# A change to a kernel

A Trainium2 kernel in raw Bass. Each change is traced through the code before it is run; then its result is given, and at the end why.

## The inputs

From the reference program:

~~~python
kernel_name = 'mk_decoder_preln_d1_seqx_r4_f8b758'
~~~

The reference program's inputs, by name, type and shape:

~~~text
x: float32 [16, 128, 256]
ctx_512: float32 [16, 128, 128]
L0_attn_w_qkv: float32 [3072, 256]
L0_attn_w_proj: float32 [256, 1024]
L0_attn_b_proj: float32 [256]
L0_xattn_Wq: float32 [256, 1024]
L0_xattn_Wk: float32 [128, 1024]
L0_xattn_Wv: float32 [128, 1024]
L0_xattn_Wo: float32 [1024, 256]
L0_xattn_bo: float32 [256]
L0_ffn_wi_w: float32 [1024, 256]
L0_ffn_wo_w: float32 [256, 1024]
L0_ffn_lora_As: float32 [8, 16, 256]
L0_ffn_lora_Bs: float32 [8, 1024, 16]
L0_ffn_top_k_indices: int32 [2]
L0_ffn_top_k_values: float32 [2]
~~~

## The kernel

This version passes the check below. Parts that the changes do not touch are left out, as marked.

~~~python
import numpy as np
import concourse.bass as bass
from concourse import mybir
from concourse.alu_op_type import AluOpType as ALU
F32 = mybir.dt.float32
F32R = mybir.dt.float32r
BF16 = mybir.dt.bfloat16
I16 = mybir.dt.int16
I32 = mybir.dt.int32
ACT = mybir.ActivationFunctionType
AX = mybir.AxisListType.X
P = 128
B, NT, D = 16, 128, 256
H, DH = 16, 64
E = H * DH
F = 1024
CTX = 128
RANK = 16
GB = 4
G = B // GB
TOK = GB * NT
KD = D // P
NP = H // 2
NF = F // P
NQ = 4
STEP = 256
QW = E // NQ
# ... lines 28 to 31 left out
def sbuf_map(nc):
    state = {"at": (nc.sbuf_base + 63) // 64 * 64}
    def place(name, shape, dtype, at=None):
        nbytes = int(np.prod(shape[1:])) * mybir.dt.size(dtype)
        nbytes = (nbytes + 31) // 32 * 32
        if at is None:
            at = state["at"]
            state["at"] = at + nbytes
        return nc.alloc_sbuf_tensor_at(name, list(shape), dtype, offset=at), at, at + nbytes
    return place, state
BLOCKS = 3 * NP
LAG = 3
def build(nc, x, ctxT, wqk, wv, wp, b_proj, wB, bo, wiT, wdT, lora_A, lora_AT, lora_BT, top_i, top_v, out):
    place, mem = sbuf_map(nc)
    def sb(name, shape, dtype, at=None):
        return place(name, shape, dtype, at)[0]
    x_sb = sb("x_sb", [P, B, D], F32)
    region_a = mem["at"]
    wqk_hi = sb("wqk_hi", [P, NP, KD, 2, P], F32R)
    wqk_lo, wqk_at, _ = place("wqk_lo", [P, NP, KD, 2, P], F32R)
    wv_hi = sb("wv_hi", [P, NQ, KD, QW], F32R)
    wv_lo, wv_at, _ = place("wv_lo", [P, NQ, KD, QW], F32R)
    region_p = mem["at"]
# ... lines 55 to 66 stand in the diff
    xnT_lo = sb("xnT_lo", [P, KD, TOK], F32R)
    v_sb = sb("v_sb", [P, GB, E], F32)
    q_sb = sb("q_sb", [P, 2, TOK], F32)
    k_sb = sb("k_sb", [P, 2, TOK], F32)
    e_sb = sb("e_sb", [P, 2, 8, NT], F32)
    p_int, p_at, _ = place("p_int", [P, 2, 8, NT], I16)
    s_sgn, s_at, _ = place("s_sgn", [P, 2, TOK], BF16)
    la0_raw, _, nxt = place("la0_raw", [96, D], F32, at=p_at)
    la0, _, nxt = place("la0", [96, D], F32R, at=nxt)
    o_sgn = sb("o_sgn", [P, TOK], BF16)
    aT_sb = sb("aT_sb", [P, 8, NT], F32)
    oT_hi = sb("oT_hi", [P, TOK], F32R)
    oT_lo = sb("oT_lo", [P, TOK], F32R)
    sgn = sb("sgn", [P, 2, TOK], BF16)
    ri = sb("ri", [P, 2, TOK], I16)
    near = sb("near", [P, TOK], F32)
    si = sb("si", [P, 2, TOK], I16)
    oi = sb("oi", [P, TOK], I16)
    zi = sb("zi", [P, 2, TOK], I16)
    ident = sb("ident", [P, P], F32)
    ident_b = sb("ident_b", [P, P], BF16)
    bias_a = sb("bias_a", [P, D], F32)
    bn_st = sb("bn_st", [P, GB, 6], F32)
    mv = sb("mv", [P, GB, 2], F32)
    veps = sb("veps", [P, GB], F32)
    rstd = sb("rstd", [P, GB], F32)
    mhalf = sb("mhalf", [P, GB], F32)
    sums = sb("sums", [P, 8], F32)
    rsum = sb("rsum", [P, 2, 8], F32)
    rsc = sb("rsc", [P, 2, 8], F32)
    neg_max = sb("neg_max", [P, 8], F32)
    bias_b = sb("bias_b", [P, D], F32)
# ... lines 99 to 111 stand in the diff
    wd_hi, wd_lo, wd_raw = (w[:, 2:4, :].rearrange("p a (f d) -> p (a f) d", d=D) for w in (cw_hi, cw_lo, cw_raw))
    lb1T, _, nxt = place("lb1T", [96, F], F32R, at=region_p)
    lb2T, _, nxt = place("lb2T", [96, F], F32R, at=nxt)
    laT_hi, _, nxt = place("laT_hi", [P, KD, P], F32R, at=nxt)
    laT_lo, _, nxt = place("laT_lo", [P, KD, P], F32R, at=nxt)
    lb_raw, _, nxt = place("lb_raw", [96, F], F32, at=nxt)
    la_raw, _, nxt = place("la_raw", [P, KD, 2 * RANK], F32, at=nxt)
    assert nxt <= region_b
    hid0, _, nxt = place("hid0", [P, 2, TOK], F32, at=region_b)
    relu1, _, nxt = place("relu1", [P, TOK], F32, at=nxt)
    hid, _, nxt = place("hid", [P, 2, TOK], F32, at=nxt)
    lowT, _, nxt = place("lowT", [96, TOK], F32R, at=nxt)
    oT2_hi, _, nxt = place("oT2_hi", [P, TOK], F32R, at=nxt)
    oT2_lo, _, nxt = place("oT2_lo", [P, TOK], F32R, at=nxt)
    assert nxt <= region_b + 4 * 4 * E
    tile_hi, tile_lo = (oT2_hi, oT_hi), (oT2_lo, oT_lo)
    assert mem["at"] <= nc.sbuf_usable_end, mem["at"] - nc.sbuf_usable_end
    banks = [nc.alloc_psum_tensor(f"bank{i}", [P, 512], F32) for i in range(8)]
    y_ps = banks[0:2]
    proj_ps = banks[2:4]
    s_ps = banks[4:6]
    t_ps = banks[6]
    o_ps = banks[7]
    one_ps, v_ps = banks[2], banks[3]
    pT_ps = (banks[3], banks[6])
    low_ps = banks[2]
    up_ps = banks[4:8]
    last_ps = banks[0:4]
    def sem(name):
        return nc.alloc_semaphore(name)
    ld_x = [None] + [sem(f"ld_x{g}") for g in range(1, G)]
    ld_x0 = [sem(f"ld_x0_{b}") for b in range(GB)]
    ld_qk = [sem(f"ld_qk{s}") for s in range(NP)]
    ld_v = [sem(f"ld_v{q}") for q in range(NQ)]
    lh_qk = [None] + [sem(f"lh_qk{s}") for s in range(1, NP)]
# ... lines 147 to 158 stand in the diff
    b_z, b_xb, b_x = sem("b_z"), sem("b_xb"), sem("b_x")
    g_la, g_la0, g_lb, cw_done = sem("g_la"), sem("g_la0"), sem("g_lb"), sem("cw_done")
    m_mm, m_sum, m_hi = (sem(n) for n in ("m_mm", "m_sum", "m_hi"))
    c_t, c_thi, c_tlo, c_u, c_u2 = (sem(n) for n in ("c_t", "c_thi", "c_tlo", "c_u", "c_u2"))
    c_g0, c_r1, c_g, c_ghi, c_glo, c_y0, c_dn, c_x = (
        sem(n) for n in ("c_g0", "c_r1", "c_g", "c_ghi", "c_glo", "c_y0", "c_dn", "c_x"))
    c_y, c_xb = sem("c_y"), sem("c_xb")
    g_const, g_rstd = sem("g_const"), sem("g_rstd")
    idb = sem("idb")
    ln_bn, ln_mv, ln_xn, ln_T, ln_hi, ln_lo = (sem(n) for n in ("ln_bn", "ln_mv", "ln_xn", "ln_T", "ln_hi", "ln_lo"))
    g_veps = sem("g_veps")
    a_blk, a_sgn, a_ri, a_fx = sem("a_blk"), sem("a_sgn"), sem("a_ri"), sem("a_fx")
    a_S, a_ssgn, a_si, a_clip, a_e = (sem(n) for n in ("a_S", "a_ssgn", "a_si", "a_clip", "a_e"))
    a_rs, a_rsc, a_p, a_T, a_aT = (sem(n) for n in ("a_rs", "a_rsc", "a_p", "a_T", "a_aT"))
    a_av, a_osgn, a_oi, a_ohi, a_olo, a_pj = (sem(n) for n in ("a_av", "a_osgn", "a_oi", "a_ohi", "a_olo", "a_pj"))
    a_z, a_zn, a_zi, a_zf, a_x = (sem(n) for n in ("a_z", "a_zn", "a_zi", "a_zf", "a_x"))
    g_bias = sem("g_bias")
    def wait(eng, s, value):
        if isinstance(value, int) and value <= 0:
            return
        eng.wait_ge(s, value)
    LOW_ORDER = (("qk", 1), ("qk", 2), ("v", 1), ("qk", 3), ("qk", 4), ("v", 2), ("p", 0), ("qk", 5), ("p", 1),
                 ("qk", 6), ("v", 3), ("p", 2), ("qk", 7), ("p", 3))
    def low_count(kind, i):
        return LOW_ORDER.index((kind, i)) + 1
    def low_part(kind, i):
        if kind == "p":
            return (w[:, 2 * i:2 * i + 2, :].rearrange("p a d -> p (a d)") for w in (wp_raw, wp_hi, wp_lo))
        if kind == "v":
# ... lines 188 to 196 stand in the diff
        @block.sync
        def _(sp):
            def load_x(g):
                sp.dma_start(x_sb[:, g * GB:(g + 1) * GB, :],
                             x[g * GB:(g + 1) * GB].rearrange("b p d -> p b d")).then_inc(ld_x[g], 16)
            for b in range(2):
                sp.dma_start(x_sb[:, b, :], x[b]).then_inc(ld_x0[b], 16)
            sp.dma_start(wqk_raw[:, 0, :, :, :], wqk[:, 0, :, :, :]).then_inc(ld_qk[0], 16)
            sp.wait_ge(ld_qk[0], 16)
            for kind, i in LOW_ORDER:
                if kind == "qk":
                    sp.dma_start(wqk_raw[:, i, :, :, :], wqk[:, i, :, :, :]).then_inc(ld_qk[i], 16)
                elif kind == "v":
                    sp.dma_start(wv_raw[:, i, :, :], wv[:, i, :, :]).then_inc(ld_v[i], 16)
                elif i == 0:
                    sp.dma_start(wp_raw[:, :, :], wp).then_inc(ld_wp, 16)
                if (kind, i) == ("qk", 4):
                    load_x(1)
            sp.dma_start(bias_a[:, :], b_proj.partition_broadcast(P)).then_inc(ld_b, 16)
            for g in range(2, G):
                load_x(g)
            sp.dma_start(bias_b[:, :], bo.partition_broadcast(P)).then_inc(ld_bb, 16)
# ... lines 219 to 249 stand in the diff
                             x_sb[:, 2 * n:2 * n + 2, :]).then_inc(out_done, 16)
            for b in range(0, GB, 2):
                sp.wait_ge(c_xb, b + 1)
                sp.dma_start(out[(G - 1) * GB + b], x_sb[:, (G - 1) * GB + b, :]).then_inc(out_done, 16)
            sp.wait_ge(out_done, 16 * (2 * G - 2 + GB))
        @block.gpsimd
        def _(pool):
            def load_high(kind, i):
                if kind == "v":
                    nc.gpsimd.dma_start(wv_hi[:, i, :, :], wv[:, i, :, :]).then_inc(lh_v[i], 16)
# ... lines 260 to 263 left out
            def minus_high(lo, raw, hi, width):
                for c in range(0, width, STEP):
                    last = nc.gpsimd.tensor_tensor(lo[:, c:c + STEP], raw[:, c:c + STEP], hi[:, c:c + STEP].bitcast(F32),
                                                   ALU.subtract)
                return last
            def make_low(kind, i):
# ... lines 270 to 273 left out
                minus_high(lo, raw, hi, 512).then_inc(w_lo, 1)
# ... lines 275 to 299 left out
            def a_limited(g, j):
# ... lines 301 to 304 left out
                nc.gpsimd.tensor_scalar(near[:, :], raw_b[:, j * TOK:(j + 1) * TOK], 0.5, -0.5, ALU.min,
                                        ALU.max).then_inc(a_zn, 1)
            def a_add_rows(g, j):
# ... lines 308 to 310 left out
                nc.gpsimd.tensor_scalar(raw_b[:, j * TOK:(j + 1) * TOK], zi[:, j, :], LOW, 1.0 / FIX, ALU.max,
# ... lines 312 to 314 left out
                for b in range(2):
                    xx = x_sb[:, bass.ds((g - 1) * GB + 2 * j + b, 1), :].rearrange("p a d -> p (a d)")
                    i = nc.gpsimd.tensor_tensor(xx, xx, raw_b[:, j * TOK + b * D:j * TOK + (b + 1) * D], ALU.add)
                i.then_inc(a_x, 1)
            def a_slot(g, s, first=False, last=False):
# ... lines 320 to 322 left out
                    inv_std(g + 1, scaled=not last)
                if not (first and s == 0):
                    a_weights(NP * g + s - 1, (s - 1) % 2)
                if first and s == 5:
                    pool.wait_ge(ld_b, 16)
                    nc.gpsimd.tensor_scalar(bias_a[:, :], bias_a[:, :], FIX, 0.0, ALU.mult, ALU.add).then_inc(g_bias, 1)
                    pool.wait_ge(g_bias, 1)
                if not first and s == 3:
                    a_limited(g, 0)
                if not first and s == 4:
# ... lines 333 to 344 stand in the diff
            inv_std(0, scaled=True)
            for part in LOW_ORDER[0:6]:
                load_high(*part)
            pool.wait_ge(ln_xn, 1)
            for part in LOW_ORDER[0:3]:
                make_low(*part)
            for part in LOW_ORDER[6:9]:
                load_high(*part)
            pool.wait_ge(a_clip, 2)
            for part in LOW_ORDER[3:5]:
                make_low(*part)
            nc.gpsimd.sem_inc(a_x, 2)
            for s in range(NP):
                a_slot(0, s, first=True)
                if s == 0:
                    for part in LOW_ORDER[9:]:
                        load_high(*part)
                if s < 5:
# ... lines 363 to 369 stand in the diff
                for s in range(NP):
                    a_slot(g, s)
            for s in range(NP):
                a_slot(G - 1, s, last=True)
            a_weights(NP * G - 1, 1)
            def b_weights(n, half):
                wait(pool, b_rs, n + 1)
                wait(pool, b_T, n - 1)
                nc.gpsimd.sem_inc(g_tick, 1)
# ... lines 379 to 381 left out
            def b_add_bias(g, j):
# ... lines 383 to 387 left out
                for b in range(2):
                    xx = x_sb[:, bass.ds(g * GB + 2 * j + b, 1), :].rearrange("p a d -> p (a d)")
                    i = nc.gpsimd.tensor_tensor(xx, xx, bias_b[:, :], ALU.add)
                i.then_inc(b_xb, 1)
            def b_add_rows(g, j):
# ... lines 393 to 395 left out
                for b in range(2):
                    xx = x_sb[:, bass.ds((g - 1) * GB + 2 * j + b, 1), :].rearrange("p a d -> p (a d)")
                    i = nc.gpsimd.tensor_tensor(xx, xx, raw_b[:, j * TOK + b * D:j * TOK + (b + 1) * D], ALU.add)
                i.then_inc(b_x, 1)
            def merged_low(c):
# ... lines 401 to 403 left out
                i = minus_high(lo, raw, hi, TOK)
                if c % 2 == 1:
                    i.then_inc(cw_done, 1)
            def b_slot(g, s, first=False, merging=False):
# ... lines 408 to 417 left out
                if s == 2 and not first and not merging:
                    pool.wait_ge(ld_wd, 16)
                    pool.wait_ge(lh_wd, 16)
                    raw, hi, lo = (w[:, bass.ds(g, 1), :].rearrange("p a f -> p (a f)") for w in (cw_raw, cw_hi, cw_lo))
                    minus_high(lo, raw, hi, F).then_inc(cw_done, 1)
# ... lines 423 to 426 left out
                if merging:
                    if s == 0:
                        pool.wait_ge(ld_lb, 16 * 6)
                        pool.wait_ge(g_lb, 2)
                        nc.gpsimd.tensor_copy(lb1T[:, :], lb_raw[:, :]).then_inc(g_lb, 1)
                    if s == 1:
                        pool.wait_ge(g_lb, 3)
                        pool.wait_ge(b_xb, 4)
                        for c in range(0, F, STEP):
                            i = nc.gpsimd.tensor_tensor(lb1T[64:96, c:c + STEP], lb_raw[64:96, c:c + STEP],
                                                        lb1T[64:96, c:c + STEP].bitcast(F32), ALU.subtract)
# ... lines 438 to 444 left out
            for s in range(NP):
                b_slot(0, s, first=True)
                if s == 0:
                    nc.gpsimd.dma_start(wd_hi[:, :, :], wdT).then_inc(lh_wd, 16)
                if s == 6:
                    pool.wait_ge(ld_la, 32)
                    for j in range(4):
                        i = nc.gpsimd.tensor_copy(laT_hi[:, :, 32 * j:32 * j + 32], la_raw[:, :, :])
                    i.then_inc(g_la, 1)
                    pool.wait_ge(g_la, 1)
                    for j in range(4):
                        i = nc.gpsimd.tensor_tensor(laT_lo[:, :, 32 * j:32 * j + 32], la_raw[:, :, :],
                                                    laT_hi[:, :, 32 * j:32 * j + 32].bitcast(F32), ALU.subtract)
                    i.then_inc(cw_done, 1)
                    pool.wait_ge(ld_la0, 16 * 3)
                    nc.gpsimd.tensor_copy(la0[:, :], la0_raw[:, :]).then_inc(g_la0, 1)
                    pool.wait_ge(g_la0, 2)
                    nc.gpsimd.tensor_tensor(la0[32:64, :], la0_raw[32:64, :], la0[32:64, :].bitcast(F32),
                                            ALU.subtract).then_inc(g_la0, 1)
                    pool.wait_ge(g_la0, 3)
                if s == 3:
                    pool.wait_ge(a_T, NP * G)
                    nc.gpsimd.memset(la0_raw[:, :], 0.0).then_inc(g_la0, 1)
                    nc.gpsimd.memset(lora_sign[:, :], 1.0).then_inc(g_lb, 1)
                    pool.wait_ge(g_lb, 1)
                    for j in range(3):
                        i = nc.gpsimd.memset(lora_sign[32 * j:32 * j + RANK, :], -1.0)
# ... lines 472 to 475 left out
            with pool.Fori(2, G) as g:
# ... lines 477 to 482 left out
            for j in range(2):
                xx = x_sb[:, (G - 1) * GB + 2 * j:(G - 1) * GB + 2 * j + 2, :].rearrange("p a d -> p (a d)")
                nc.gpsimd.tensor_tensor(xx, xx, raw_b[:, j * TOK:(j + 1) * TOK], ALU.add).then_inc(b_x, 1)
# ... lines 486 to 488 left out
        def _(pe):
            def split3(out_, w_pair, m_pair, first, last, **kw):
                (wh, wl), (mh, ml) = w_pair, m_pair
                pe.matmul(out_, wl, mh, start=first, stop=False, **kw)
                pe.matmul(out_, wh, ml, start=False, stop=False, **kw)
                return pe.matmul(out_, wh, mh, start=False, stop=last, **kw)
            pe.wait_ge(g_warm, 1)
            def keep_busy(count):
                for _ in range(count):
# ... lines 498 to 508 left out
            def a_block_free(g, m):
                if m < 2:
                    wait(pe, ln_lo, 2 * g + 1 + m)
                else:
                    wait(pe, a_ri, BLOCKS * g + m - 1)
            def a_block(g, m, weights):
                a_block_free(g, m)
                for kt in range(KD):
                    if m == 0 and kt == 1:
                        wait(pe, ln_lo, 2 * g + 2)
                    last = split3(proj_ps[m % 2][:, :], [w[:, kt, :] for w in weights],
                                  [t[:, kt, :] for t in (xnT_hi, xnT_lo)], kt == 0, kt == KD - 1)
                last.then_inc(a_blk, 1)
            def a_rows(g, s):
                m = 3 * s + 2
                a_block_free(g, m)
                for i in range(2):
                    b = 2 * (s % 2) + i
                    for kt in range(KD):
                        last = split3(proj_ps[m % 2][:, i * QW:(i + 1) * QW],
                                      [t[:, kt, b * P:(b + 1) * P] for t in (xnT_hi, xnT_lo)],
                                      [w[:, s // 2, kt, :] for w in (wv_hi, wv_lo)], i == 0 and kt == 0, kt == KD - 1,
                                      skip_group_check=True)
# ... lines 532 to 549 left out
            def project_out(n, p, ready, done, weights, y_free, batches=range(GB)):
# ... lines 551 to 553 left out
                for b in batches:
                    first = p == 0 and b % 2 == 0
                    last = split3(y_ps[b // 2][:, (b % 2) * D:(b % 2 + 1) * D],
                                  [t[:, b * P:(b + 1) * P] for t in (oT_hi, oT_lo)],
                                  [w[:, p, :] for w in weights], first, p == NP - 1, skip_group_check=True)
# ... lines 559 to 571 left out
            def a_slot(g, s, first=False):
# ... lines 573 to 580 left out
                def project(batches=range(GB)):
                    if not (first and s <= LAG):
# ... lines 583 to 585 left out
                        project_out(n - LAG - 1, p, a_olo, a_pj, (wp_hi, wp_lo), (a_z, 2 * g), batches)
# ... lines 587 to 594 left out
                if lagged:
                    p = (s - LAG) % NP
                    gg = g if s >= LAG else g - 1
                    a_attend(n - LAG, p, BLOCKS * gg + 6 * (p // 2) + 6)
                if s == NP - 1:
                    normed_T(g + 1, lambda: wait(pe, a_ri, BLOCKS * (g + 1)))
                a_scores(n, s, BLOCKS * g + 3 * s + 2)
            normed_T(0, lambda: None)
            keep_busy(5)
            pe.wait_ge(w0_lo, 1)
            pe.wait_ge(idb, 1)
            for s in range(NP):
                a_slot(0, s, first=True)
# ... lines 608 to 614 stand in the diff
                    wait(pe, b_k, NP * g + s)
                    for kt in range(KD):
                        last = split3(one_ps[:, :], [w[kt][:, s * P:(s + 1) * P] for w in (wq_hi, wq_lo)],
# ... lines 618 to 635 stand in the diff
                if isinstance(n, int) and n == 0:
                    wait(pe, a_aT, NP * G)
                wait(pe, b_pT, n)
                for hh in range(2):
                    if hh == 1 and summed:
                        pe.wait_ge(m_sum, summed)
                    for b in range(GB):
                        last = pe.transpose(pT_ps[hh][:, b * P:(b + 1) * P], p_f[:, half, GB * hh + b, :], ident[:, :])
                last.then_inc(b_T, 1)
            def b_attend(n, p, v_count):
                wait(pe, b_pT, n + 1)
                wait(pe, b_v, v_count)
# ... lines 648 to 656 left out
            def b_scores(g, n, s):
                wait(pe, b_q, n + 1)
                wait(pe, b_k, n + 1)
# ... lines 660 to 670 left out
            def b_merge(c):
                if c == 0:
                    pe.wait_ge(g_la0, 3)
                    pe.wait_ge(g_lb, 4)
                kt, half = c // 2, c % 2
                pe.matmul(pT_ps[1][:, :], la0[:, kt * P:(kt + 1) * P], lb1T[:, half * TOK:(half + 1) * TOK],
                          start=True, stop=True).then_inc(m_mm, 1)
            def b_slot(g, s, first=False, drain=False, merging=False):
                n = NP * g + s
                lagged = not (first and s < LAG) and not (drain and s >= LAG)
                def transposes():
                    if first and s < LAG:
                        a_transpose(NP * G + s - LAG, (s - LAG) % 2)
                    if lagged:
                        if s == 0:
                            wait(pe, ln_lo, 2 * (G + g) + 2)
                        if s > 0 and not drain:
                            wait(pe, b_v, NP * g + s)
                        b_transpose(n - LAG, (s - LAG) % 2, s - 3 if merging and s > 3 else 0)
                def project(batches=range(GB)):
                    p = (s - LAG - 1) % NP
                    if first and s <= LAG:
                        project_out(NP * G + s - LAG - 1, p, a_olo, a_pj, (wp_hi, wp_lo), None, batches)
                    else:
                        project_out(n - LAG - 1, p, b_olo, b_pj, (wo_hi, wo_lo),
                                    (a_z, 2 * G) if first else (b_z, 2 * g), batches)
                def attend():
                    if first and s < LAG:
                        p = NP + s - LAG
                        a_attend(NP * G + s - LAG, p, BLOCKS * (G - 1) + 6 * (p // 2) + 6)
# ... lines 701 to 737 left out
                        b_merge(s - 3)
                    b_block(g, s, "k")
                attend()
                if s == NP - 1:
                    def free():
                        wait(pe, b_k, n + 1)
                        wait(pe, b_v, n + 1)
                    normed_T(G + g + 1, free)
                b_scores(g, n, s)
            for s in range(NP):
# ... lines 748 to 754 stand in the diff
                wait(pe, ln_lo, 2 * (2 * G + g) + 2)
                if first:
                    pe.wait_ge(cw_done, 5)
                    pe.wait_ge(b_k, NP * G)
                for kt in range(KD):
                    last = split3(low_ps[:, :], [w[:, kt, :] for w in (laT_hi, laT_lo)],
                                  [t[:, kt, :] for t in (xnT_hi, xnT_lo)], kt == 0, kt == KD - 1)
                last.then_inc(c_t, 1)
            def c_up(g, s):
                if isinstance(g, int) and g == 0:
                    pe.wait_ge(*(((b_e, NP * G),) * 2 + ((b_pT, NP * G), (b_olo, NP * G)))[s % 4])
                wait(pe, c_r1, NF * g + s - 3)
                for kt in range(KD):
                    last = split3(up_ps[s % 4][:, :], [w[:, kt, s * P:(s + 1) * P] for w in (wi_hi, wi_lo)],
                                  [t[:, kt, :] for t in (xnT_hi, xnT_lo)], kt == 0, kt == KD - 1)
                last.then_inc(c_u, 1)
            def c_low_rank(g, p, n):
# ... lines 772 to 774 left out
                pe.matmul(up_ps[p % 4][:, :], lb2T[:, p * P:(p + 1) * P], lowT[:, :], start=False, stop=True,
                          skip_group_check=True).then_inc(c_u2, 1)
            for s in range(LAG):
                b_slot(G, s, drain=True)
            def c_slot(g, s, first=False, last=False, drain=False):
# ... lines 780 to 786 left out
                if not (first and s < 3):
# ... lines 788 to 794 left out
                    for b in range(GB):
                        bank, col = (last_ps[b], 0) if last_group else (y_ps[b // 2], (b % 2) * D)
                        last = split3(bank[:, col:col + D],
                                      [t[p % 2][:, b * P:(b + 1) * P] for t in (tile_hi, tile_lo)],
                                      [w[:, p, :] for w in (wd_hi, wd_lo)],
                                      p == 0 and (b % 2 == 0 or last_group), p == NF - 1, skip_group_check=True)
# ... lines 801 to 816 left out
            with pe.Fori(1, G - 1) as g:
# ... lines 818 to 824 left out
        def _(act):
# ... lines 826 to 828 left out
            for kind, raw_in in (("qk", ld_qk[0]), ("v", ld_v[0])):
                act.wait_ge(raw_in, 16)
                raw, hi, _ = low_part(kind, 0)
                nc.scalar.copy(hi, raw).then_inc(w0_hi, 1)
            def xnT_high(n):
                for kt in range(KD):
                    wait(act, ln_T, 2 * n + kt + 1)
                    nc.scalar.copy(xnT_hi[:, kt, :], proj_ps[kt][:, :]).then_inc(ln_hi, 1)
            def sign_of(g, m):
                wait(act, a_blk, BLOCKS * g + m + 1)
                wait(act, a_ri, BLOCKS * g + m - 1)
# ... lines 840 to 859 left out
            def a_out_high(n):
                wait(act, a_oi, n + 1)
                wait(act, a_pj, n)
                nc.scalar.copy(oT_hi[:, :], oi[:, :]).then_inc(a_ohi, 1)
# ... lines 864 to 888 left out
            with act.Fori(1, G) as g:
                for s in range(NP):
                    a_slot(g, s)
            def b_y_out(g):
# ... lines 893 to 897 left out
                for j in range(2):
                    nc.scalar.copy(raw_b[:, j * TOK:(j + 1) * TOK], y_ps[j][:, :]).then_inc(b_z, 1)
            def merged_high(c):
                act.wait_ge(m_sum, c + 1)
                kt, half = c // 2, c % 2
                nc.scalar.copy(cw_hi[:, kt, half * TOK:(half + 1) * TOK],
                               cw_raw[:, kt, half * TOK:(half + 1) * TOK]).then_inc(m_hi, 1)
            def b_slot(g, s, first=False, drain=False, merging=False):
                n = NP * g + s
                lagged = not (first and s < LAG) and not (drain and s >= LAG)
                def exps(hh):
                    if hh == 0:
                        if first and s in (1, 2):
                            wait(act, a_p, NP * G - 2 + s)
                        wait(act, b_p, n - 2)
                        wait(act, b_rs, n - 1)
                    wait(act, b_mx, 2 * n - 1 + hh)
                    for t in range(GB * hh, GB * hh + GB):
                        last = nc.scalar.activation(e_sb[:, (s - 1) % 2, t, :], s_ps[hh][:, (t % 4) * P:(t % 4 + 1) * P], ACT.Exp,
                                                    bias=neg_max[:, t:t + 1], scale=-1.0,
                                                    accum_out=sums[:, t:t + 1])
                    if hh == 1:
# ... lines 920 to 929 stand in the diff
                    wait(act, b_blk, BLOCKS * g + 3 * s + 1)
                    if first and s < 2:
                        wait(act, a_S, 2 * (NP * G + s) - 2)
                    nc.scalar.activation(q_sb[:, s % 2, :], one_ps[:, :], ACT.Copy, scale=-DH ** -0.5).then_inc(b_q, 1)
                if first and s < LAG:
                    a_weightsT(NP * G + s - LAG)
                if first and s == 0:
                    a_exp(NP * G - 1, 1, 0)
                    a_exp(NP * G - 1, 1, 1)
# ... lines 939 to 947 left out
                if lagged:
                    wait(act, b_av, n - LAG + 1)
                    if first and s == LAG:
                        wait(act, a_pj, NP * G)
                    wait(act, b_pj, n - LAG)
                    nc.scalar.copy(oT_hi[:, :], o_ps[:, :]).then_inc(b_ohi, 1)
# ... lines 954 to 963 left out
            with act.Fori(2, G) as g:
                for s in range(NP):
                    b_slot(g, s)
            def c_low_high(g):
                wait(act, c_t, g + 1)
                nc.scalar.copy(lowT[:, :], low_ps[0:96, :]).then_inc(c_thi, 1)
# ... lines 970 to 973 left out
            def c_slot(g, s, first=False, last=False, drain=False):
# ... lines 975 to 984 left out
                if not (first and s < 1) and not (drain and s >= 1):
# ... lines 986 to 989 left out
                    nc.scalar.copy(tile_hi[p % 2][:, :], hid[:, p % 2, :]).then_inc(c_ghi, 1)
# ... lines 991 to 994 left out
            with act.Fori(1, G - 1) as g:
# ... lines 996 to 1004 left out
        def _(dve):
            V = nc.vector
            def norm_stats(n, g, batches=range(GB)):
                for b in batches:
                    i = V.bn_stats(bn_st[:, b, :], x_sb[:, bass.ds(g * GB + b, 1), :].rearrange("p a d -> p (a d)"))
                if GB - 1 in batches:
                    i.then_inc(ln_bn, 1)
            def add_last_rows(b):
                wait(dve, c_y, b + 1)
                xx = x_sb[:, (G - 1) * GB + b, :]
                V.tensor_tensor(xx, xx, last_ps[b][:, 0:D], ALU.add).then_inc(c_xb, 1)
            def add_rows(gp, j, z, done):
                xx = x_sb[:, bass.ds(gp * GB + 2 * j, 2), :].rearrange("p a d -> p (a d)")
                V.tensor_tensor(xx, xx, z, ALU.add).then_inc(done, 1)
            def norm_moments():
                for b in range(GB):
                    i = V.bn_aggr(mv[:, b, :], bn_st[:, b, :])
                i.then_inc(ln_mv, 1)
            def norm_apply(n, g, T_count, batches=range(GB)):
                wait(dve, T_count[0], T_count[1])
                wait(dve, g_rstd, n + 1)
                for b in batches:
                    i = V.tensor_scalar(xn[:, b, :], x_sb[:, bass.ds(g * GB + b, 1), :].rearrange("p a d -> p (a d)"),
                                        mv[:, b, 0:1], rstd[:, b:b + 1], ALU.subtract, ALU.mult)
# ... lines 1029 to 1037 left out
            V.tensor_tensor(lo, raw, hi.bitcast(F32), ALU.subtract).then_inc(w0_lo, 1)
            norm_apply(0, 0, (ln_T, 0))
            dve.wait_ge(g_const, 4)
            V.tensor_copy(ident_b[:, :], ident[:, :]).then_inc(idb, 1)
            def xnT_low(n):
                for kt in range(KD):
                    wait(dve, ln_hi, 2 * n + kt + 1)
                    V.tensor_tensor(xnT_lo[:, kt, :], proj_ps[kt][:, :], xnT_hi[:, kt, :].bitcast(F32),
                                    ALU.subtract).then_inc(ln_lo, 1)
            def to_int(g, m):
                wait(dve, a_sgn, BLOCKS * g + m + 1)
                wait(dve, a_fx, BLOCKS * g + m - 1)
                V.scalar_tensor_tensor(ri[:, m % 2, :], sgn[:, m % 2, :], -0.5, proj_ps[m % 2][:, :],
                                       ALU.mult, ALU.add).then_inc(a_ri, 1)
            def clipped(g, m, dst, src, scale):
                wait(dve, a_ri, BLOCKS * g + m + 1)
                V.tensor_scalar(dst, src, LOW, scale, ALU.max, ALU.mult).then_inc(a_fx, 1)
# ... lines 1055 to 1063 left out
            def v_rows(s):
                return v_sb[:, 2 * (s % 2):2 * (s % 2) + 2, QW * (s // 2):QW * (s // 2) + QW]
            def a_out(n):
                wait(dve, a_osgn, n + 1)
                wait(dve, a_olo, n)
                V.scalar_tensor_tensor(oi[:, :], o_sgn[:, :], -0.5, o_ps[:, :], ALU.mult, ALU.add).then_inc(a_oi, 1)
            def a_out_low(n):
                wait(dve, a_pj, n)
                wait(dve, a_ohi, n + 1)
                V.tensor_tensor(oT_lo[:, :], oi[:, :], oT_hi[:, :].bitcast(F32), ALU.subtract).then_inc(a_olo, 1)
            def a_recip(n, half):
                wait(dve, a_e, 2 * n + 2)
                wait(dve, a_rsc, n - 1)
                V.reciprocal(rsum[:, half, :], sums[:, :]).then_inc(a_rs, 1)
            def y_out(g):
                wait(dve, a_pj, NP * g)
                wait(dve, a_x, 2 * g)
                bias = bias_a[:, :].rearrange("p (a d) -> p a d", a=1).broadcast_to([P, 2, D])
                for j in range(2):
                    V.tensor_tensor(raw_b[:, j * TOK:(j + 1) * TOK].rearrange("p (a d) -> p a d", a=2),
                                    y_ps[j][:, :].rearrange("p (a d) -> p a d", a=2), bias, ALU.add).then_inc(a_z, 1)
            def round_y(g, j):
                count = 2 * (g - 1) + j + 1
                wait(dve, a_zn, count)
                V.scalar_tensor_tensor(zi[:, j, :], raw_b[:, j * TOK:(j + 1) * TOK], GROW, near[:, :], ALU.mult,
                                       ALU.subtract).then_inc(a_zi, 1)
# ... lines 1090 to 1099 left out
            def a_slot(g, s, first=False):
# ... lines 1101 to 1127 left out
                for i in range(2):
                    wait(dve, a_ssgn, 2 * n + i + 1)
                    V.scalar_tensor_tensor(si[:, i, :], s_sgn[:, i, :], -0.5, s_ps[i][:, :], ALU.mult,
                                           ALU.add).then_inc(a_si, 1)
                for i in range(2):
                    wait(dve, a_si, 2 * n + i + 1)
                    V.tensor_scalar(si[:, i, :], si[:, i, :], LOW, None, ALU.max).then_inc(a_clip, 1)
            dve.wait_ge(w0_hi, 2)
            raw, hi, lo = low_part("v", 0)
            V.tensor_tensor(lo, raw, hi.bitcast(F32), ALU.subtract).then_inc(w0_lo, 1)
# ... lines 1138 to 1140 left out
            with dve.Fori(1, G) as g:
                for s in range(NP):
                    a_slot(g, s)
            def c_expert0(g, s, n):
                wait(dve, c_u, n + 1)
                wait(dve, c_g, n - 1)
                V.tensor_scalar(hid0[:, s % 2, :], up_ps[s % 4][:, :], 0.0, top_sb[:, 0:1], ALU.max,
                                ALU.mult).then_inc(c_g0, 1)
            def b_v_rows(g, s):
                wait(dve, b_blk, BLOCKS * g + 3 * s + 2)
                V.tensor_copy(v_rows(s), v_ps[:, :].rearrange("p (a c) -> p a c", a=2)).then_inc(b_v, 1)
            def merged_sum(c):
                if c == 0:
                    dve.wait_ge(ld_wi, 16)
# ... lines 1155 to 1157 left out
                V.tensor_tensor(w, w, pT_ps[1][:, :], ALU.add).then_inc(m_sum, 1)
            def b_k_rows(g, s):
                n = NP * g + s
                if isinstance(n, int) and n < 2:
                    wait(dve, a_S, 2 * (NP * G + s) - 2)
                wait(dve, b_S, 2 * n - 2)
                wait(dve, b_blk, BLOCKS * g + 3 * s + 3)
                V.tensor_copy(k_sb[:, s % 2, :], one_ps[:, :]).then_inc(b_k, 1)
            def b_slot(g, s, first=False, drain=False, merging=False):
                n = NP * g + s
                lagged = not (first and s < LAG) and not (drain and s >= LAG)
                if (not (first and s == 0)) and not (drain and s >= 1):
                    for hh in range(2):
                        wait(dve, b_S, 2 * n - 1 + hh)
# ... lines 1172 to 1180 stand in the diff
                    wait(dve, b_T, n - LAG + 1)
                    if first and s == LAG:
                        wait(dve, a_av, NP * G)
                    wait(dve, b_av, n - LAG)
                    for hh in range(2):
                        V.tensor_copy(aT_sb[:, GB * hh:GB * hh + GB, :].rearrange("p a t -> p (a t)"),
                                      pT_ps[hh][:, :]).then_inc((b_pT0, b_pT)[hh], 1)
                if drain and s == LAG - 1:
                    for up in range(2):
                        c_expert0(0, up, up)
# ... lines 1191 to 1211 left out
                if (not (first and s == 0)) and not (drain and s >= 1):
# ... lines 1213 to 1216 left out
                    V.reciprocal(rsum[:, (s - 1) % 2, :], sums[:, :]).then_inc(b_rs, 1)
# ... lines 1218 to 1223 left out
                if lagged:
                    wait(dve, b_ohi, n - LAG + 1)
                    V.tensor_tensor(oT_lo[:, :], o_ps[:, :], oT_hi[:, :].bitcast(F32), ALU.subtract).then_inc(b_olo, 1)
# ... lines 1227 to 1234 left out
            with dve.Fori(2, G) as g:
# ... lines 1236 to 1238 left out
            def c_low_low(g):
                wait(dve, c_thi, g + 1)
                V.tensor_tensor(lowT[32:64, :], low_ps[32:64, :], lowT[32:64, :].bitcast(F32),
                                ALU.subtract).then_inc(c_tlo, 1)
# ... lines 1243 to 1246 left out
            def c_slot(g, s, first=False, last=False, drain=False):
# ... lines 1248 to 1255 left out
                if not (first and s < 2) and not (drain and s >= 2):
                    p = (s - 2) % NF
                    wait(dve, c_ghi, n - 1)
                    V.tensor_tensor(tile_lo[p % 2][:, :], hid[:, p % 2, :], tile_hi[p % 2][:, :].bitcast(F32),
                                    ALU.subtract).then_inc(c_glo, 1)
                if s == NF - 1 and not last:
                    xnT_low(2 * G + g + 1)
                if not (first and s < 1) and not (drain and s >= 1):
# ... lines 1264 to 1266 left out
                    V.scalar_tensor_tensor(hid[:, p % 2, :], relu1[:, :], top_sb[:, 1:2], hid0[:, p % 2, :], ALU.mult,
# ... lines 1268 to 1286 left out
            with dve.Fori(1, G - 1) as g:
# ... lines 1288 to 1293 left out
INPUTS = ["x", "ctx_512", "L0_attn_w_qkv", "L0_attn_w_proj", "L0_attn_b_proj", "L0_xattn_Wq", "L0_xattn_Wk",
          "L0_xattn_Wv", "L0_xattn_Wo", "L0_xattn_bo", "L0_ffn_wi_w", "L0_ffn_wo_w", "L0_ffn_lora_As",
          "L0_ffn_lora_Bs", "L0_ffn_top_k_indices", "L0_ffn_top_k_values"]
def kernel(**inputs):
    import concourse.bacc as bacc
    from concourse.bass_utils import run_bass_kernel_spmd
    nc = bacc.Bacc("TRN2", target_bir_lowering=False, num_devices=1)
    given = {name: np.asarray(inputs[name]) for name in INPUTS}
    w_qkv = given["L0_attn_w_qkv"].reshape(3, NP, P, KD, P)
    laid_out = {
        "x": given["x"],
        "ctxT": given["ctx_512"].reshape(B * NT, CTX).T,
        "wqk": w_qkv[0:2].transpose(4, 1, 3, 0, 2),
        "wv": w_qkv[2].reshape(NQ, QW, KD, P).transpose(3, 0, 2, 1),
# ... lines 1308 to 1315 stand in the diff
        "lora_A": given["L0_ffn_lora_As"],
        "lora_AT": given["L0_ffn_lora_As"].reshape(-1, RANK, KD, P).transpose(0, 3, 2, 1),
        "lora_BT": given["L0_ffn_lora_Bs"].transpose(0, 2, 1),
        "top_i": given["L0_ffn_top_k_indices"],
        "top_v": given["L0_ffn_top_k_values"],
    }
    arrays, args = {}, []
    for name, a in laid_out.items():
        a = np.ascontiguousarray(a)
        arrays[f"in_{name}"] = a
        args.append(nc.dram_tensor(f"in_{name}", a.shape, mybir.dt.from_np(a.dtype), kind="ExternalInput").ap())
    out = nc.dram_tensor("out", (B, NT, D), F32, kind="ExternalOutput").ap()
# ... lines 1328 to 1330 left out
~~~

## The check

Each version is built for the chip and then run in the instruction-level simulator with its race detector on. The run must end, and the outputs must be finite and agree with the reference within bounds. A version can fail by a data race, a semaphore race, a deadlock, NaN or inf, wrong values, a read of memory that it has not written, or a refusal by the build. The simulator fills memory that was never written with NaN and refuses most reads of bytes that still belong to an earlier tile. The race detector takes semaphore waits and drains, with what follows from them, as order. Queue order serves between TensorE's matmuls and transposes, except in the row-tile case below; on another engine it does not order a compute instruction's write after an earlier compute instruction's read, whatever the distance. It also counts as data races, when nothing orders them, two engines on one PSUM bank and 32-partition quadrant, reads included; two matmuls from different row tiles of one tiling mode into one bank and quadrant; and two Pool instructions in which different Q7 cores both read or both write the same 16 partitions, the cores being counted from each operand's start partition. A wait on an engine's compute instruction covers its earlier compute instructions. Most reads of SBUF or PSUM bytes last written under another tensor's name are refused, padding included.

## Change 1, to the kernel above

~~~diff
--- before.py
+++ after.py
@@ -55,12 +55,13 @@
     wp_hi = sb("wp_hi", [P, NP, D], F32R)
     wp_lo, wp_at, _ = place("wp_lo", [P, NP, D], F32R)
     region_b = mem["at"]
-    wB_hi = sb("wB_hi", [P, 6, E], F32R)
-    wB_lo, wB_at, _ = place("wB_lo", [P, 6, E], F32R)
+    wB_hi = sb("wB_hi", [P, 4, E], F32R)
+    wB_at = mem["at"]
     wqk_raw = sb("wqk_raw", [P, NP, KD, 2, P], F32, at=wqk_at)
     wv_raw = sb("wv_raw", [P, NQ, KD, QW], F32, at=wv_at)
     wp_raw = sb("wp_raw", [P, NP, D], F32, at=wp_at)
-    wB_raw = sb("wB_raw", [P, 6, E], F32, at=wB_at)
+    wB_raw = sb("wB_raw", [P, 6, E], F32)
+    wB_lo = sb("wB_lo", [P, 4, E], F32R, at=wB_at)
     raw_b = sb("raw_b", [P, E], F32)
     xn = sb("xn", [P, GB, D], F32)
     xnT_hi = sb("xnT_hi", [P, KD, TOK], F32R)
@@ -99,13 +100,11 @@
     growth = sb("growth", [P, 8], F32)
     lora_sign = sb("lora_sign", [96, 1], F32)
     top_sb = sb("top_sb", [P, 2], F32)
+    idx_sb = sb("idx_sb", [1, 2], I32)
     cw_hi, _, nxt = place("cw_hi", [P, 4, F], F32R, at=region_a)
     cw_lo, cw_at, nxt = place("cw_lo", [P, 4, F], F32R, at=nxt)
     p_f, _, nxt = place("p_f", [P, 2, 8, NT], F32, at=nxt)
-    cT_raw, _, nxt = place("cT_raw", [P, TOK], F32, at=nxt)
-    cT_hi, _, nxt = place("cT_hi", [P, TOK], F32R, at=nxt)
-    cT_lo, _, nxt = place("cT_lo", [P, TOK], F32R, at=nxt)
-    idx_sb, _, nxt = place("idx_sb", [1, 2], I32, at=nxt)
+    cT_sb, _, nxt = place("cT_sb", [P, G, TOK], F32, at=nxt)
     assert nxt <= region_p
     cw_raw = sb("cw_raw", [P, 4, F], F32, at=cw_at)
     wi_hi, wi_lo, wi_raw = (w[:, 0:2, :] for w in (cw_hi, cw_lo, cw_raw))
@@ -147,12 +146,12 @@
     lh_v = [None] + [sem(f"lh_v{q}") for q in range(1, NQ)]
     lh_wp, lh_wB, lh_wd = (sem(n) for n in ("lh_wp", "lh_wB", "lh_wd"))
     ld_wp, ld_b, ld_bb, ld_top, out_done = (sem(n) for n in ("ld_wp", "ld_b", "ld_bb", "ld_top", "out_done"))
-    ld_wB, ld_ctx, ld_idx = sem("ld_wB"), sem("ld_ctx"), sem("ld_idx")
+    ld_wB, ld_idx = sem("ld_wB"), sem("ld_idx")
+    ld_ctx = [sem(f"ld_ctx{g}") for g in range(G)]
     ld_wi, ld_wd, ld_la, ld_la0, ld_lb = (sem(n) for n in ("ld_wi", "ld_wd", "ld_la", "ld_la0", "ld_lb"))
     g_warm = sem("g_warm")
     w0_hi, w0_lo, w_lo, wB_done, g_tick = sem("w0_hi"), sem("w0_lo"), sem("w_lo"), sem("wB_done"), sem("g_tick")
-    b_chi, b_clo, b_blk, b_q, b_k, b_v = (
-        sem(n) for n in ("b_chi", "b_clo", "b_blk", "b_q", "b_k", "b_v"))
+    b_blk, b_q, b_k, b_v = (sem(n) for n in ("b_blk", "b_q", "b_k", "b_v"))
     b_pT0 = sem("b_pT0")
     b_S, b_mx, b_e, b_rs, b_p, b_T = (sem(n) for n in ("b_S", "b_mx", "b_e", "b_rs", "b_p", "b_T"))
     b_pT, b_av, b_ohi, b_olo, b_pj = (sem(n) for n in ("b_pT", "b_av", "b_ohi", "b_olo", "b_pj"))
@@ -188,9 +187,8 @@
             return (w[:, i, :, :].rearrange("p k c -> p (k c)") for w in (wv_raw, wv_hi, wv_lo))
         return (w[:, i, :, :, :].rearrange("p k a c -> p (k a c)") for w in (wqk_raw, wqk_hi, wqk_lo))
     wq_hi, wq_lo = ([w[:, i, :] for i in range(KD)] for w in (wB_hi, wB_lo))
-    wk_hi, wk_lo = wB_hi[:, 2, :], wB_lo[:, 2, :]
-    wvB_hi, wvB_lo = wB_hi[:, 3, :], wB_lo[:, 3, :]
-    wo_hi, wo_lo = (w[:, 4:6, :].rearrange("p a (t d) -> p (a t) d", d=D) for w in (wB_hi, wB_lo))
+    wkB, wvB = wB_raw[:, 4, :], wB_raw[:, 5, :]
+    wo_hi, wo_lo = (w[:, 2:4, :].rearrange("p a (t d) -> p (a t) d", d=D) for w in (wB_hi, wB_lo))
     def merge_chunk(c):
         return slice(c // 2, c // 2 + 1), slice(TOK * (c % 2), TOK * (c % 2) + TOK)
     with nc.Block() as block:
@@ -219,31 +217,28 @@
             sp.dma_start(top_sb[:, :], top_v.partition_broadcast(P)).then_inc(ld_top, 16)
             sp.dma_start(wB_raw[:, :, :], wB).then_inc(ld_wB, 16)
             sp.wait_ge(a_blk, BLOCKS * (G - 1) + 18)
-            sp.dma_start(cT_raw[:, :], ctxT[:, 0:TOK]).then_inc(ld_ctx, 16)
+            for g in range(G - 1):
+                sp.dma_start(cT_sb[:, g, :], ctxT[:, g * TOK:(g + 1) * TOK]).then_inc(ld_ctx[g], 16)
             sp.wait_ge(a_blk, BLOCKS * G)
+            sp.dma_start(cT_sb[:, G - 1, :], ctxT[:, (G - 1) * TOK:G * TOK]).then_inc(ld_ctx[G - 1], 16)
             sp.dma_start(idx_sb[:, :], top_i.rearrange("(a k) -> a k", a=1)).then_inc(ld_idx, 16)
-            for g in range(G):
-                if g > 0:
-                    wait(sp, b_clo, g)
-                    sp.dma_start(cT_raw[:, :], ctxT[:, g * TOK:(g + 1) * TOK]).then_inc(ld_ctx, 16)
-                else:
-                    sp.dma_start(wi_raw[:, :, :], wiT).then_inc(ld_wi, 16)
-                    sp.dma_start(wd_raw[:, :, :], wdT).then_inc(ld_wd, 16)
-                    sp.wait_ge(a_pj, NP * G)
-                    sp.wait_ge(ld_idx, 16)
-                    for k in range(2):
-                        expert = sp.value_load(idx_sb[0:1, k:k + 1], min_val=0, max_val=lora_AT.shape[0] - 1)
-                        sp.dma_start(la_raw[:, :, k * RANK:(k + 1) * RANK],
-                                     lora_AT[bass.ds(expert, 1), :, :, :].rearrange("a p k r -> p (a k) r")).then_inc(ld_la, 16)
-                        if k == 0:
-                            sp.wait_ge(g_la0, 1)
-                        for j in range(3):
-                            at = 32 * j + k * RANK
-                            if k == 0:
-                                sp.dma_start(la0_raw[at:at + RANK, :],
-                                             lora_A[bass.ds(expert, 1), :, :].rearrange("a r d -> (a r) d")).then_inc(ld_la0, 16)
-                            sp.dma_start(lb_raw[at:at + RANK, :],
-                                         lora_BT[bass.ds(expert, 1), :, :].rearrange("a r f -> (a r) f")).then_inc(ld_lb, 16)
+            sp.dma_start(wi_raw[:, :, :], wiT).then_inc(ld_wi, 16)
+            sp.dma_start(wd_raw[:, :, :], wdT).then_inc(ld_wd, 16)
+            sp.wait_ge(a_pj, NP * G)
+            sp.wait_ge(ld_idx, 16)
+            for k in range(2):
+                expert = sp.value_load(idx_sb[0:1, k:k + 1], min_val=0, max_val=lora_AT.shape[0] - 1)
+                sp.dma_start(la_raw[:, :, k * RANK:(k + 1) * RANK],
+                             lora_AT[bass.ds(expert, 1), :, :, :].rearrange("a p k r -> p (a k) r")).then_inc(ld_la, 16)
+                if k == 0:
+                    sp.wait_ge(g_la0, 1)
+                for j in range(3):
+                    at = 32 * j + k * RANK
+                    if k == 0:
+                        sp.dma_start(la0_raw[at:at + RANK, :],
+                                     lora_A[bass.ds(expert, 1), :, :].rearrange("a r d -> (a r) d")).then_inc(ld_la0, 16)
+                    sp.dma_start(lb_raw[at:at + RANK, :],
+                                 lora_BT[bass.ds(expert, 1), :, :].rearrange("a r f -> (a r) f")).then_inc(ld_lb, 16)
             for n in range(2 * G - 2):
                 sp.wait_ge(c_x, n + 1)
                 sp.dma_start(out[2 * n:2 * n + 2].rearrange("b p d -> p b d"),
@@ -333,12 +328,7 @@
                     a_limited(g, 1)
                 if not first and s in (4, 5):
                     a_add_rows(g, s - 4)
-                if last and s == 6:
-                    pool.wait_ge(ld_ctx, 16)
-                    nc.gpsimd.tensor_copy(cT_hi[:, :], cT_raw[:, :]).then_inc(b_chi, 1)
-                    pool.wait_ge(b_chi, 1)
-                    minus_high(cT_lo, cT_raw, cT_hi, TOK).then_inc(b_clo, 1)
-                if not first and s in (0, 2):
+                if not first and not last and s in (0, 2):
                     chunk = 2 * (g - 1) + s // 2
                     raw, hi, lo = (w[:, bass.ds(chunk, 1), :].rearrange("p a e -> p (a e)") for w in (wB_raw, wB_hi, wB_lo))
                     minus_high(lo, raw, hi, E).then_inc(wB_done, 1)
@@ -363,7 +353,7 @@
                     for part in LOW_ORDER[5 + (0, 1, 3, 5, 7)[s]:5 + (1, 3, 5, 7, 9)[s]]:
                         make_low(*part)
                 if s == 3:
-                    nc.gpsimd.dma_start(wB_hi[:, :, :], wB).then_inc(lh_wB, 16)
+                    nc.gpsimd.dma_start(wB_hi[:, 0:4, :], wB[:, 0:4, :]).then_inc(lh_wB, 16)
             pool.wait_ge(ld_wB, 16)
             pool.wait_ge(lh_wB, 16)
             with pool.Fori(1, G - 1) as g:
@@ -608,7 +598,7 @@
             with pe.Fori(1, G) as g:
                 for s in range(NP):
                     a_slot(g, s)
-            pe.wait_ge(wB_done, 6)
+            pe.wait_ge(wB_done, 4)
             def b_block(g, s, what):
                 if what == "q":
                     wait(pe, ln_lo, 2 * (G + g) + 2)
@@ -618,18 +608,16 @@
                                       [t[:, kt, :] for t in (xnT_hi, xnT_lo)], kt == 0, kt == KD - 1)
                 elif what == "k":
                     wait(pe, b_q, NP * g + s + 1)
-                    last = split3(one_ps[:, :], [w[:, s * P:(s + 1) * P] for w in (wk_hi, wk_lo)],
-                                  [t[:, :] for t in (cT_hi, cT_lo)], True, True)
+                    last = pe.matmul(one_ps[:, :], wkB[:, s * P:(s + 1) * P], cT_sb[:, g, :], start=True, stop=True)
                 else:
                     wait(pe, b_pT0, NP * g + s - LAG + 1)
                     if s == 0:
-                        wait(pe, b_clo, g + 1)
+                        pe.wait_ge(ld_ctx[g], 16)
                     col = QW * (s // 2)
                     for i in range(2):
                         b = 2 * (s % 2) + i
-                        last = split3(v_ps[:, i * QW:(i + 1) * QW], [t[:, b * P:(b + 1) * P] for t in (cT_hi, cT_lo)],
-                                      [w[:, col:col + QW] for w in (wvB_hi, wvB_lo)], i == 0, True,
-                                      skip_group_check=True)
+                        last = pe.matmul(v_ps[:, i * QW:(i + 1) * QW], cT_sb[:, g, b * P:(b + 1) * P], wvB[:, col:col + QW],
+                                         start=i == 0, stop=True, skip_group_check=True)
                 last.then_inc(b_blk, 1)
             def b_transpose(n, half, summed=0):
                 wait(pe, b_p, n + 1)
@@ -748,7 +736,7 @@
                 b_slot(0, s, first=True)
             for s in range(NP):
                 b_slot(1, s, merging=True)
-            with pe.Fori(2, G) as g:
+            for g in range(2, G):
                 for s in range(NP):
                     b_slot(g, s)
             def c_low(g, first):
@@ -920,10 +908,6 @@
                         last.then_inc(b_e, 1)
                 ahead = s == 0 and not first and not drain
                 if not drain:
-                    if s == 0 and not first:
-                        wait(act, ld_ctx, 16 * (g + 1))
-                        wait(act, b_blk, BLOCKS * g)
-                        nc.scalar.copy(cT_hi[:, :], cT_raw[:, :]).then_inc(b_chi, 1)
                     if ahead:
                         exps(0)
                     wait(act, b_S, 2 * n - 2)
@@ -1172,9 +1156,6 @@
                         half = slice(GB * hh, GB * hh + GB)
                         V.tensor_reduce(neg_max[:, half], s_ps[hh][:, :].rearrange("p (a t) -> p a t", a=GB), AX,
                                         ALU.min).then_inc(b_mx, 1)
-                if s == 0 and not first and not drain:
-                    wait(dve, b_chi, g + 1)
-                    V.tensor_tensor(cT_lo[:, :], cT_raw[:, :], cT_hi[:, :].bitcast(F32), ALU.subtract).then_inc(b_clo, 1)
                 if first and 1 <= s <= LAG:
                     a_out_low(NP * G + s - 1 - LAG)
                 if lagged:
@@ -1308,8 +1289,8 @@
         "wp": given["L0_attn_w_proj"].reshape(D, NP, P).transpose(2, 1, 0),
         "b_proj": given["L0_attn_b_proj"],
         "wB": np.concatenate([given["L0_xattn_Wq"].reshape(KD, P, E).transpose(1, 0, 2),
-                              given["L0_xattn_Wk"][:, None, :], given["L0_xattn_Wv"][:, None, :],
-                              given["L0_xattn_Wo"].reshape(NP, P, D).transpose(1, 0, 2).reshape(P, 2, E)], axis=1),
+                              given["L0_xattn_Wo"].reshape(NP, P, D).transpose(1, 0, 2).reshape(P, 2, E),
+                              given["L0_xattn_Wk"][:, None, :], given["L0_xattn_Wv"][:, None, :]], axis=1),
         "bo": given["L0_xattn_bo"],
         "wiT": given["L0_ffn_wi_w"].reshape(F, KD, P).transpose(2, 1, 0),
         "wdT": given["L0_ffn_wo_w"].reshape(D, NF, P).transpose(2, 1, 0),
~~~

### Trace

1. The diff, hunk by hunk.
 - Memory: `wB_hi` and `wB_lo` shrink from 6 to 4 rows, `wB_raw` keeps 6 rows at `wB_at`, and `wB_lo` lies over it.
 - Overlays: `cT_raw/cT_hi/cT_lo` become `cT_sb [P, G, TOK]` F32, and `idx_sb` becomes a tensor of its own.
 - Semaphores: `ld_ctx` becomes a list of four; `b_chi` and `b_clo` go.
 - Rows: Wk and Wv are raw rows 4 and 5; Wo moves to rows 2:4.
 - sync: all context is loaded ahead, with three slices after `a_blk` 18 of the last group and one after `BLOCKS * G`.
 - gpsimd: the context split goes, `wB_done` chunks run in the middle groups only, and the `wB_hi` DMA covers 4 rows.
 - PE: `wB_done` 4, single F32 matmuls for k and v, `ld_ctx[g]`, and a Python loop over g.
 - act and dve: the context splits go.
 - host: `wB` is reordered.

2. Sizes. A row of E is 4096 bytes. `wB_hi` is 16384 and `wB_raw` 24576, so 40960 against 49152 before. `idx_sb` adds 32 bytes. The total falls.
 Region a: `wqk_hi` 16384, `wqk_lo` 16384, `wv_hi` 8192, `wv_lo` 8192, which is 49152. The overlays are `cw_hi` 16384, `cw_lo` 16384, `p_f` 8192 and `cT_sb` 4*2048 = 8192, again 49152. `assert nxt <= region_p` holds with equality.

3. Does a context load overwrite weights still in use? `cT_sb` starts at 40960, exactly `wv_lo`, and slice g covers quarter q = g (2048 bytes each).
 `a_rows` reads `w[:, s // 2, kt, :]` and is block m = 3s+2. Quarter 2 is last read at s = 5, m = 17, count 18. sync waits `a_blk, BLOCKS * (G - 1) + 18` before slices 0 to 2. Quarter 3 ends at s = 7, count 24, and slice 3 follows `a_blk, BLOCKS * G`. Each slice has its own semaphore at 16, which meets the rule of the Trainium skill's page "DMA: Bandwidth & Descriptors" that only the full 16 means the data has landed. Closed.

4. Do the k and v readers wait for the context? `b_blk` numbering is q = 3s+1, v = 3s+2 (`b_v_rows`), k = 3s+3 (`b_k_rows`), so v comes before k on PE. v at s = 0 has `pe.wait_ge(ld_ctx[g], 16)`. For g = 0, 1, 2, 3 this is a distinct semaphore set once. Later slots and every k follow that wait in PE's own stream. g must be an int for list and slice; `b_slot(0..)`, `b_slot(1..)` and `for g in range(2, G)` give ints. At g = G the drain issues no such block: the old wait for `b_clo` G+1 could never have been met.

5. Who writes the bytes of `wkB` and `wvB`? The load `wB_raw[:, :, :]` on `ld_wB` covers rows 4 and 5. Chunks `2 * (g - 1) + s // 2` for g = 1, 2 and s = 0, 2 are 0, 1, 2, 3, so `wB_lo` overwrites rows 0 to 3 only. Rows 4 and 5 keep the name under which they were written. Pool waits `ld_wB, 16` before any chunk, and PE waits `wB_done, 4`, so PE is ordered after the load. Four increments meet the wait of 4; a wait left at 6 would hang, but it is changed.

6. Is the in-place low part right? `minus_high` reads `raw[:, c:c + STEP]` and `hi`, and writes `lo` over the same addresses, element for element, in one Pool instruction. Each chunk is read once as raw, before its bytes become `wB_lo`. `wB_hi[:, 0:4, :]` from `wB[:, 0:4, :]` is a casting DMA on gpsimd, which is where casts belong.

7. Are the new matmuls legal? `wkB[:, s * P:(s + 1) * P]` is 128 by 128 F32, the moving part 128 by 512 F32, and the output one bank. For v, 128 by 128 times 128 by 256 goes twice into `v_ps`: the first has start, the second `start=i == 0` = False on columns 256 to 511. The page "PSUM — Partial Sum Buffer" states that `first_mm` clears the whole bank's bits and a later group on disjoint columns overwrites. Both products contract CTX = 128 in one step. Dropping the three-term split for full F32 does not lose precision.

8. Does the host order match? Rows are Wq 0:2, Wo 2:4, Wk 4, Wv 5. `wq` uses `w[:, i, :]` for i = 0, 1, `wo` uses `w[:, 2:4, :]`, and `wkB`/`wvB` use 4 and 5. All agree.

9. Which waits left with the removed blocks? act lost `ld_ctx` and `b_blk, BLOCKS * g`. The q copy still waits `b_blk` 3s+1 beyond that, and `exps(0)` has `b_p`, `b_rs` and `b_mx`.
 dve lost `b_chi`. Its next writes, to `aT_sb`, wait `b_T` and `b_av`; `v_rows(0)` waits its `b_blk`, and those v columns serve p = 0, 1 of the previous group, attended before the `b_av, n - LAG` count.
 PE lost `b_clo`, which at s = 0 also implied earlier dve work. The bank 3 reads by dve are covered by `free()` with `b_v, n + 1` at slot 7, and `b_pT0` guards the v write. For g = 0, q's `ln_lo, 2 * (G + g) + 2` covers the dve reads of banks 2 and 3. Closed.

10. Region b is the serious place. `hid0` 0–4096, `relu1` 4096–6144, `hid` 6144–10240, `lowT` 10240–12288, `oT2_hi` 12288–14336, `oT2_lo` 14336–16384. Formerly rows 2 and 3 there held Wk and Wv; now they hold `wo_hi`, 1024 bytes per p from 8192. So `hid[1]` meets p = 0, 1, `lowT` p = 2, 3, `oT2_hi` p = 4, 5, and `oT2_lo` p = 6, 7. Are the last group's projections finished first?

11. Projection p runs at slot p + 4: p = 0 to 3 in slots 4 to 7 of the last group, p = 4, 5, 6 in drain slots 0, 1, 2, and p = 7 after the drain.
 `lowT` is written after `c_t`, and `c_low` needs `ln_lo` of group 2G, whose `normed_T` is issued in slot 7 behind `attend()`. p = 2 is in slot 6. p = 3 is in slot 7, where the placing of `project` is not printed; the drain slots follow.
 `tile_hi[0]` is written by act in feed-forward slot 1 from `hid[:, 0, :]`, which needs the first low-rank product. `tile_lo[0]` follows at dve slot 2, after `c_ghi`.

12. p = 7 is the closest pair. By the b pattern it falls in feed-forward slot 0 on PE. The write of `oT2_lo` comes at dve slot 2, behind slots 0 and 1 of dve. `c_expert0` waits `c_u`, with two calls already in the drain, which suggests a lookahead of two: slot 1 would wait for `c_up(0, 3)`, issued in PE slot 1, after the projection. MATMULs complete in program order per the Trainium skill's page "TensorE: Matmul & The Clock Gate", so that wait would cover p = 7. The lines placing the projection and `c_low_rank` are left out, so this rests on the printed slot pattern. `hid[1]` is later still and meets only p = 0, 1.

13. Weighing. Loads, counts, shapes, names and sizes all close. The riskiest new access is the write of `tile_lo[0]` (`oT2_lo`) over `wo_hi` p = 7; the nearest printed ordering is `wait(dve, c_u, n + 1)` in `c_expert0` together with `wait(dve, c_ghi, n - 1)`. If that failed it would be a data race. The printed lines show no fault, so the forecast is a pass.

Verdict before the run: it passes the check (chance of passing: 82 in 100).

### Result

The version failed with a data race.

~~~text
RaceCondition: Single-core race (core 0)
WRITE(oT2_lo_117) without proper synchronization with prior op READ(wB_hi_56) which is PE instruction #3492, but this WRITE is only synchronized with PE instructions through #3480.
Prior Instruction I-4709 :  PE Matmult out=[dt.float32@bank1_set+256:[[512, 128], [1, 256]]] in=[dt.float32r@wB_hi_56_set+3840:[[4096, 128], [1, 256]], dt.float32r@oT_hi_76_set+384:[[512, 128], [1, 128]]] start_tensor_calc=False stop_tensor_calc=True tile_size=(128, 128) tile_position=(0, 0)  update:S[b_pj]++1
Current Instruction I-8373 : DVE TensorTensor wait:S[c_ghi]>=1 out=[dt.float32r@oT2_lo_117_set:[[512, 128], [1, 512]]] in=[dt.float32@hid_114_set:[[1024, 128], [1, 512]], dt.float32@oT2_hi_116_set:[[512, 128], [1, 512]]] op=AluOpType.subtract  update:S[c_glo]++1
~~~

## Trying a fix

DVE wrote `oT2_lo`, which is `tile_lo[0]`, while its waits reached PE only through #3480. PE #3492 reads `wB_hi` at element 3840. Since `wo_hi` starts at row 2, element 2048, and (3840 - 2048) / 256 = 7, this is p = 7 of the last projection. Those bytes, 15360 to 16383, lie in `oT2_lo`, 14336 to 16383. The change's `w[:, 2:4, :]` for `wo_hi` put Wo there; rows 4:6 lay beyond the overlays. Step 12 named the pair but trusted `c_u`; the run shows that neither it nor `c_ghi` covers #3492. Likely the lookahead is not the two assumed. A repair can order the first `tile_lo[0]` write after `b_pj` reaches `NP * G`. A wait at that write keeps the smaller layout; p = 0 to 6 lie before #3480.

~~~diff
--- before.py
+++ after.py
@@ -1238,4 +1238,6 @@
                     p = (s - 2) % NF
                     wait(dve, c_ghi, n - 1)
+                    if first and s == 2:
+                        wait(dve, b_pj, NP * G)
                     V.tensor_tensor(tile_lo[p % 2][:, :], hid[:, p % 2, :], tile_hi[p % 2][:, :].bitcast(F32),
                                     ALU.subtract).then_inc(c_glo, 1)
~~~

The increment of `b_pj` sits on #3492 itself, so a wait for `NP * G` = 32 covers every read of `wo_hi`. DVE's last `b_olo` is issued in the drain, before this wait, and PE needs `c_glo` only for the later down projection, so no cycle is visible. No space is added. The left-out projection place and a later race over region b remain the risks; the evidence favours a pass. Chance of passing: 86 in 100.

The patched version passed the check.

The pass confirms that `wait(dve, b_pj, NP * G)` closes the race without a deadlock; the patched version was not run on a chip. It cures the fault and keeps the whole change, at the price that the first `tile_lo[0]` write, and the DVE work queued behind it, waits until projection p = 7 is done. That PE needs `c_glo` "only for the later down projection", and where p = 7 is issued, were guesses at left-out lines.

## Why change 1 failed

The deciding rule is the check's: a write over bytes that another engine read earlier needs a path of semaphore waits or drains from that read. Before the change Wo began 16384 bytes into `wB_hi`, where the feed-forward overlays end, so the layout protected it and no such wait was needed.

The Trainium skill's architecture page calls unsynchronised access to the same memory a real hazard, so a chip is exposed too. Whether its timing would corrupt Wo was not run.

The trace in hindsight. Step 12 found the exact pair, then closed it with "slot 1 would wait for `c_up(0, 3)`, issued in PE slot 1, after the projection". The lookahead of two was guessed from the drain's two `c_expert0` calls, and the place of the projection from the slot pattern. The message refutes the conclusion that these put p = 7 before the write.

The printed code gave warning. The wait directly before that write is `c_ghi`, and no printed wait of DVE there names `b_pj`. `tile_lo = (oT2_lo, oT_lo)` gives tile 0 a buffer separate from the `oT_lo` that projection 7 reads, a sign that tile 0 may be made while that projection runs. The unchanged `assert nxt <= region_b + 4 * 4 * E` had bounded overlays to rows without Wo; after the move it no longer did. Step 13 therefore should not have treated the pair as ordered. The address ranges in step 10 recount correctly.

To carry over. When a weight is moved to other rows of a buffer that later tiles overlay, recompute which slices each overlay covers, and demand a named path of semaphore waits or drains from the last read of each slice to the overlay's first write over it. A slot pattern inferred for the other engine is not such a path.
